# Query splits of later batches spread over alternate groups on GpSimd, with the load queue waiting on the store DMAs' own semaphore

A Trainium2 kernel in raw Bass, reviewed for correctness before it was run.

## The reference

~~~python
import numpy as np
import jax
import jax.numpy as jnp
def _softmax(x, axis=-1):
    return jax.nn.softmax(x, axis=axis)
def _gelu(x):
    return jax.nn.gelu(x, approximate=True)
def _silu(x):
    return jax.nn.silu(x)
def _sigmoid(x):
    return jax.nn.sigmoid(x)
def _layernorm(x, axis=-1, eps=1e-05):
    m = jnp.mean(x, axis=axis, keepdims=True)
    v = jnp.var(x, axis=axis, keepdims=True)
    return (x - m) / jnp.sqrt(v + eps)
def _scatter_add(tgt, idx, src, axis=0):
    return tgt.at[idx].add(src)
def _segment_sum(src, seg, n):
    return jax.ops.segment_sum(src, seg, n)
kernel_name = 'mk_prb_d1_jaxref_r8_6c5516'
def setup_inputs(seed: int=0):
    np.random.seed(seed)
    _w = jnp.asarray
    def _L0_attn_setup():
        import jax, jax.numpy as jnp
        import numpy as np
        DIM, H, G = (128, 16, 4)
        HD = DIM // H
        HKV = H // G
        def rotate_half(x):
            return jnp.concatenate([-x[..., 1::2], x[..., ::2]], axis=-1)
        def rope_tables(seq_len, dim, dtype):
            inv_freq = 1.0 / 10000.0 ** (jnp.arange(0, dim, 2, dtype=jnp.float32) / dim)
            pos = jnp.arange(seq_len, dtype=jnp.float32)
            sinusoid = pos[:, None] * inv_freq[None, :]
            sin = jnp.concatenate([jnp.sin(sinusoid)] * 2, -1)
            cos = jnp.concatenate([jnp.cos(sinusoid)] * 2, -1)
            return (sin.astype(dtype)[None, :, None, :], cos.astype(dtype)[None, :, None, :])
        key = jax.random.key(seed)
        ks = jax.random.split(key, 9)
        s = 0.02
        return {'hidden_states': jax.random.normal(ks[0], (2, 256, DIM), jnp.float32), 'Wq': jax.random.normal(ks[1], (DIM, DIM), jnp.float32) * s, 'bq': jnp.zeros((DIM,), jnp.float32), 'Wk': jax.random.normal(ks[2], (DIM // G, DIM), jnp.float32) * s, 'bk': jnp.zeros((DIM // G,), jnp.float32), 'Wv': jax.random.normal(ks[3], (DIM // G, DIM), jnp.float32) * s, 'bv': jnp.zeros((DIM // G,), jnp.float32), 'Wo': jax.random.normal(ks[4], (DIM, DIM), jnp.float32) * s, 'bo': jnp.zeros((DIM,), jnp.float32)}
    _L0_attn_in = _L0_attn_setup()
    def _L0_ffn_setup():
        import jax, jax.numpy as jnp
        import numpy as np
        DIM = 128
        HIDDEN = 384
        SCALE = 1.0 / 127.0
        def _dequant(w_int, dtype):
            return w_int.astype(dtype) * jnp.asarray(SCALE, dtype)
        key = jax.random.key(seed)
        k_x, k_g, k_u, k_d = jax.random.split(key, 4)
        x = jax.random.normal(k_x, (4, 256, DIM), dtype=jnp.float32)
        w_gate = jax.random.randint(k_g, (HIDDEN, DIM), -127, 128, dtype=jnp.int32)
        w_up = jax.random.randint(k_u, (HIDDEN, DIM), -127, 128, dtype=jnp.int32)
        w_down = jax.random.randint(k_d, (DIM, HIDDEN), -127, 128, dtype=jnp.int32)
        return {'x': x, 'w_gate': w_gate, 'w_up': w_up, 'w_down': w_down}
    _L0_ffn_in = _L0_ffn_setup()
    _d = {'L0_attn_hidden_states': _L0_attn_in['hidden_states'], 'L0_attn_Wq': _L0_attn_in['Wq'], 'L0_attn_bq': _L0_attn_in['bq'], 'L0_attn_Wk': _L0_attn_in['Wk'], 'L0_attn_bk': _L0_attn_in['bk'], 'L0_attn_Wv': _L0_attn_in['Wv'], 'L0_attn_bv': _L0_attn_in['bv'], 'L0_attn_Wo': _L0_attn_in['Wo'], 'L0_attn_bo': _L0_attn_in['bo'], 'L0_ffn_w_gate': _L0_ffn_in['w_gate'], 'L0_ffn_w_up': _L0_ffn_in['w_up'], 'L0_ffn_w_down': _L0_ffn_in['w_down']}
    _x0 = _d['L0_attn_hidden_states']
    _d['L0_attn_hidden_states'] = jax.random.normal(jax.random.fold_in(jax.random.key(seed), 1), (4, 1024, 128), dtype=_x0.dtype)
    del _x0
    return _d
def reference(L0_attn_hidden_states, L0_attn_Wq, L0_attn_bq, L0_attn_Wk, L0_attn_bk, L0_attn_Wv, L0_attn_bv, L0_attn_Wo, L0_attn_bo, L0_ffn_w_gate, L0_ffn_w_up, L0_ffn_w_down):
    def _L0_attn_ref(hidden_states, Wq, bq, Wk, bk, Wv, bv, Wo, bo):
        import jax, jax.numpy as jnp
        import numpy as np
        DIM, H, G = (128, 16, 4)
        HD = DIM // H
        HKV = H // G
        def rotate_half(x):
            return jnp.concatenate([-x[..., 1::2], x[..., ::2]], axis=-1)
        def rope_tables(seq_len, dim, dtype):
            inv_freq = 1.0 / 10000.0 ** (jnp.arange(0, dim, 2, dtype=jnp.float32) / dim)
            pos = jnp.arange(seq_len, dtype=jnp.float32)
            sinusoid = pos[:, None] * inv_freq[None, :]
            sin = jnp.concatenate([jnp.sin(sinusoid)] * 2, -1)
            cos = jnp.concatenate([jnp.cos(sinusoid)] * 2, -1)
            return (sin.astype(dtype)[None, :, None, :], cos.astype(dtype)[None, :, None, :])
        b, t, _ = hidden_states.shape
        q = (hidden_states @ Wq.T + bq).reshape(b, t, H, HD)
        k = (hidden_states @ Wk.T + bk).reshape(b, t, HKV, HD)
        v = (hidden_states @ Wv.T + bv).reshape(b, t, HKV, HD)
        sin, cos = rope_tables(t, HD, q.dtype)
        q = q * cos + rotate_half(q) * sin
        k = k * cos + rotate_half(k) * sin
        k = jnp.repeat(k, G, axis=2)
        v = jnp.repeat(v, G, axis=2)
        scale = 1.0 / jnp.sqrt(jnp.float32(HD)).astype(q.dtype)
        scores = jnp.einsum('bthd,bshd->btsh', q, k) * scale
        probs = jax.nn.softmax(scores, axis=2)
        context = jnp.einsum('btsh,bshd->bthd', probs, v).reshape(b, t, DIM)
        return context @ Wo.T + bo
    def _L0_ffn_ref(x, w_gate, w_up, w_down):
        import jax, jax.numpy as jnp
        import numpy as np
        DIM = 128
        HIDDEN = 384
        SCALE = 1.0 / 127.0
        def _dequant(w_int, dtype):
            return w_int.astype(dtype) * jnp.asarray(SCALE, dtype)
        wg = _dequant(w_gate, x.dtype)
        wu = _dequant(w_up, x.dtype)
        wd = _dequant(w_down, x.dtype)
        gate = jnp.einsum('bsd,hd->bsh', x, wg)
        up = jnp.einsum('bsd,hd->bsh', x, wu)
        h = jax.nn.silu(gate) * up
        return jnp.einsum('bsh,dh->bsd', h, wd)
    x = L0_attn_hidden_states
    xn = _layernorm(x, axis=-1)
    x = x + _L0_attn_ref(xn, L0_attn_Wq, L0_attn_bq, L0_attn_Wk, L0_attn_bk, L0_attn_Wv, L0_attn_bv, L0_attn_Wo, L0_attn_bo) + _L0_ffn_ref(xn, L0_ffn_w_gate, L0_ffn_w_up, L0_ffn_w_down)
    return x
_drawn_inputs = setup_inputs
def setup_inputs(seed=0):
    import zlib
    import numpy as np
    out = dict(_drawn_inputs(seed))
    spreads = {'L0_attn_bq': (0.0, 2.0),
     'L0_attn_bk': (0.0, 2.0),
     'L0_attn_bv': (0.0, 2.0),
     'L0_attn_bo': (0.0, 2.0)}
    factors = {'L0_attn_Wq': 64.0, 'L0_attn_Wk': 64.0, 'L0_attn_Wv': 64.0, 'L0_attn_Wo': 64.0}
    for name, (base, spread) in spreads.items():
        noise = np.random.default_rng([zlib.crc32(name.encode()), seed]).standard_normal(out[name].shape)
        drawn = base * np.exp(spread * noise) if base else spread * noise
        out[name] = jnp.asarray(drawn.astype(out[name].dtype))
    for name, factor in factors.items():
        out[name] = (out[name] * factor).astype(out[name].dtype)
    return out
~~~

## The kernel before

This version passed the check below.

Parts that the change does not touch are left out, as marked.

~~~python
from contextlib import ExitStack
import concourse.bass as bass
from concourse import mybir
F32 = mybir.dt.float32
BF16 = mybir.dt.bfloat16
I32 = mybir.dt.int32
ALU = mybir.AluOpType
ACT = mybir.ActivationFunctionType
AX = mybir.AxisListType
B, T, D = 4, 1024, 128
H, G = 16, 4
HD = D // H
KV = H // G
HID = 384
P = 128
W = 512
NT = T // P
NTT = B * NT
NG = B * KV
PARTS = 3
BLOCKS = ((0, 1), (0, 0), (0, 2), (1, 0), (1, 1), (2, 0))
MAX_ROW = len(BLOCKS) * HD
SCORE_ROW = MAX_ROW + PARTS
E_ROWS = 64
PAIRS = G // 2
NH = T // W
HT = NT // NH
STEPS = NH * NT
HW = W // 2
SLOTS = 2
HU = G * HT * 2
AU = NH * HU
PER = AU // STEPS
LEAD = 48
S_BANKS = 3
RING = 4
FIRST_RING = 3
SG = G * STEPS
CH = T * B // NG
CT = CH // P
FC = HID // P
VC = 32
SCALE = HD ** -0.5
DEQUANT = 1.0 / 127.0
EPS = 1e-5
C_S0, C_Q, C_K = 0, 2 * D, 4 * D
C_V = C_K + 2 * 32
C_O = C_V + 32
C_ALL = C_O + D
B_S0, B_S1, B_Q, B_V = 0, 2, 4, 6
Q_ROWS = P - HD * KV
PROJECTED = (1, 0, 2, 3)
assert len(PROJECTED) == B
PE_XN, PE_S1, PE_V, PE_VT, PE_Q = (3, 5, 7, 9), (11, 13, 15, 17), (19, 21), (23, 24), tuple(range(26, 42, 2))
NEG_BEHIND = HU + 1
MAX, GATE, UP, DOWN, NEG_T, CTX, STAGE, PROJ = "max", "gate", "up", "down", "neg_T", "ctx", "stage", "proj"
JOB_AT = {1: (DOWN, 0), 2: (DOWN, 1), 3: (GATE, 0), 4: (UP, 0), 5: (NEG_T, 1), 6: (GATE, 1), 7: (UP, 1), 8: (CTX, 0),
          10: (GATE, 2), 11: (UP, 2), 13: (NEG_T, 0), 16: (CTX, 1)}
FOR_NEXT = ((GATE, 0), (UP, 0), (GATE, 1), (UP, 1), (GATE, 2), (UP, 2), (NEG_T, 0))
MIDDLE = (GATE, UP, DOWN, PROJ)
OUTS = 2 * B
def output_steps(u):
    return {9: (STAGE, u), 12: (PROJ, 2 * u), 14: (PROJ, 2 * u + 1)}
OUT_AT = {KV * (b + 1) + 1 + h: output_steps(2 * b + h) for b in range(B - 1) for h in range(2)}
OUT_AT[NG - 1] = output_steps(OUTS - 2)
def ahead(jobs):
    return 2 if jobs and jobs[0][0] in MIDDLE else 3
def step_order(g, s):
    units = [(MAX, n) for n in range(PER * s + LEAD, PER * (s + 1) + LEAD) if g < NG - 1 or n < AU]
    jobs = [JOB_AT[s]] if s in JOB_AT and (g < NG - 1 or JOB_AT[s] not in FOR_NEXT) else []
    jobs += [OUT_AT[g][s]] if g in OUT_AT and s in OUT_AT[g] else []
    n = ahead(jobs)
    return units[:n] + jobs + units[n:]
def group_order(g):
    if g < 0:
        return [(MAX, AU + LEAD + i) for i in range(PER)]
    order = [o for s in range(1, STEPS + (g < NG - 1)) for o in step_order(g, s)]
    if g == NG - 1:
        order += [JOB_AT[STEPS], (STAGE, OUTS - 1), (PROJ, 2 * OUTS - 2), (PROJ, 2 * OUTS - 1)]
    return order
def ring_slots(g):
    return sum(len(group_order(k)) for k in range(g))
def unit(a):
    h, r = divmod(a, AU // NH)
    return h, (1, 0, 3, 2)[r % G], r // (2 * G), r // G % 2
def score_bank(u):
    return u % S_BANKS if u < SG - 1 else 1
def score_before(u):
    return max(v for v in range(-SG, u) if score_bank(v % SG) == score_bank(u))
def attention_swiglu(nc, x, wf, wi, biases, bo, tables, identity, out):
    q_rows = nc.dram_tensor("q_rows", (NG, G, len(BLOCKS), HD, T), BF16, kind="Internal").ap()
    k_rows = nc.dram_tensor("k_rows", (NG, len(BLOCKS), HD, T), BF16, kind="Internal").ap()
    with ExitStack() as ctx:
        def sb(name, shape, dt=F32):
            return ctx.enter_context(nc.sbuf_tensor(name, shape, dt))
        def sem(name):
            return ctx.enter_context(nc.semaphore(name))
# ... lines 98 to 108 left out
        xn_T = sb("xn_T", [P, B * T])
        ctx_all = sb("ctx_all", [P, NT, NG, G * HD])
        v_all = sb("v_all", [P, NT, NG, HD])
        v_grp = [sb(f"v_grp{i}", [P, NT, VC]) for i in range(2)]
        qa = [sb(f"qa{i}", [P, PAIRS, T], BF16) for i in range(2)]
# ... lines 114 to 139 left out
        rot, res = (ctx_all[:, i * NT // 2:(i + 1) * NT // 2, :, :].rearrange("p t g c -> p (t g c)")[:, 0:T]
                    for i in range(2))
        part = sb("part", [P, 2, PARTS, T], BF16)
        v_T = sb("v_T", [P, T])
        raw = [sb("raw0", [P, 2, T])[:, :, :],
               xn[:, 0:2, :, :].rearrange("p n t d -> p n (t d)"),
               xn[:, 2:4, :, :].rearrange("p n t d -> p n (t d)"), sb("raw", [P, 2, T])[:, :, :]]
        ctx_T = v_T
        acc_ps = ctx.enter_context(nc.psum_tensor("acc_ps", [P, W], F32))
        banks = ctx.enter_context(nc.psum_tensor("banks", [P, S_BANKS + RING, W], F32))
        s_ps = banks[:, 0:4, :].rearrange("p (n h) w -> p n h w", n=2)
        xnt_banks = (banks[:, 0, :], acc_ps[:, :])
        def bank(slot):
            return banks[:, S_BANKS + (slot + PER) % RING, :]
        def first_bank(slot):
            return banks[:, 4 + (slot - LEAD - 1) % FIRST_RING, :]
        def first_slot(a):
            return a + (a > NEG_BEHIND)
        x_in = sems("x_in", B)
        w_in = sem("w_in")
        const_in = sem("const_in")
        ffn_in = sem("ffn_in")
        ones_set = sem("ones_set")
        ones_done = sem("ones_done")
        stat = sem("stat")
        sd_done = sem("sd_done")
        newton = sem("newton")
        rstd_done = sem("rstd_done")
        xn_done = sem("xn_done")
        xn_done_act = sem("xn_done_act")
        xn_done_pool = sem("xn_done_pool")
        xnt_ps = sem("xnt_ps")
        xnt_done = sem("xnt_done")
        proj_ps = sem("proj_ps")
        rope_mul = sem("rope_mul")
        rope_sum = sem("rope_sum")
        part_hi = sem("part_hi")
        part_res = sem("part_res")
        part_mid = sem("part_mid")
        part_lo = sem("part_lo")
        q_ps = sem("q_ps")
        raw_done = sem("raw_done")
        q_step = sem("q_step")
        q_dma = sem("q_dma")
        q_stored = sem("q_stored")
        k_stored = sems("k_stored")
        q_first = sem("q_first")
        q_stored_too = sems("q_stored_too")
        vt_ps = sem("vt_ps")
        vt_done = sem("vt_done")
        v_ps = sem("v_ps")
        v_done = sem("v_done")
        w_done = sem("w_done")
        id_done = sem("id_done")
        bo_added = sem("bo_added")
        qa_loaded = sems("qa_loaded")
        qc_loaded = sems("qc_loaded")
        v_grp_done = sem("v_grp_done")
        a_ready = sem("a_ready")
        max_done = sem("max_done")
        row_done = sem("row_done")
        neg_step = sem("neg_step")
        neg_T_ps = sem("neg_T_ps")
        neg_T_done = sem("neg_T_done")
        neg_loaded = sem("neg_loaded")
        scores_ready = sem("scores_ready")
        exp_done = sem("exp_done")
        pv_done = sem("pv_done")
        acc_copied = sem("acc_copied")
        ffn_up = sem("ffn_up")
        gu_done = sem("gu_done")
        gated_done = sem("gated_done")
        hid_done = sem("hid_done")
        ffn_down = sem("ffn_down")
        y_done = sem("y_done")
        ctx_ps = sem("ctx_ps")
        rec_done = sem("rec_done")
        normed = sem("normed")
        ctx_T_ps = sem("ctx_T_ps")
        ctx_T_done = sem("ctx_T_done")
        o_ps = sem("o_ps")
        o_done = sem("o_done")
        out_stored = sem("out_stored")
        NEG = 4
        NEG_ROWS = PARTS * PAIRS * HT
        Q_STEPS = 7
        DMAS = 16 * 2 * 2
        DMAS_C = 16 * 2 * (NH + 1)
        BLOCK_DMAS = 16 * len(BLOCKS)
# ... lines 229 to 238 left out
        HALF = [slice(h * W, (h + 1) * W) for h in range(2)]
        @block.sync
        def _(sp):
            for b in range(B):
                sp.dma_start(y_all[:, b * NT:(b + 1) * NT, :],
                             x[b].rearrange("(t p) d -> p t d", p=P)).then_inc(x_in[b], 16)
            def load_k(g, k_buf, loaded):
                for e in range(2):
                    sp.dma_start(k_buf[e * E_ROWS:e * E_ROWS + MAX_ROW, :],
                                 k_rows[g].rearrange("b d t -> (b d) t")).then_inc(loaded, 16)
            def load_q(g, q_buf, loaded):
                for e in range(2):
                    heads = q_rows[g].rearrange("(a e) b d t -> e (b d) a t", e=2)[e]
                    rows = slice(e * E_ROWS, e * E_ROWS + MAX_ROW)
                    if q_buf in qa:
                        sp.dma_start(q_buf[rows, :, :], heads).then_inc(loaded, 16)
                    else:
                        for h in range(NH):
                            sp.dma_start(q_buf[rows, h, :, :], heads[:, :, h * W:(h + 1) * W]).then_inc(loaded, 16)
            def load_parts(g, q_buf, k_buf, loaded):
                load_k(g, k_buf, loaded)
                load_q(g, q_buf, loaded)
            def load_neg(g, h, par):
                sp.wait_ge(neg_T_done, NH * g + h + 1)
                for e in range(2):
                    rows = qc[par][e * E_ROWS + MAX_ROW:e * E_ROWS + SCORE_ROW, h, :, :]
                    sp.dma_start(rows.rearrange("n a c -> n (a c)"),
                                 neg_max_T[e * NEG_ROWS:(e + 1) * NEG_ROWS, :]).then_inc(neg_loaded, 16)
            def store_k(g, rows, slot, n, stored):
                for i, (c, _) in enumerate(BLOCKS):
                    if c == n:
                        sp.dma_start(k_rows[g, i, :, :], part[rows, slot, n, :]).then_inc(stored, 16)
            def store_q(g, rows, slot, n, stored):
                for i, (_, c) in enumerate(BLOCKS):
                    if c == n:
                        sp.dma_start(q_rows[g, :, i, :, :].rearrange("g j d t -> (g j) d t"),
                                     part[rows, slot, n, :]).then_inc(stored, 16)
            ready = (part_hi, part_mid, part_lo)
            for n in range(PARTS):
                sp.wait_ge(ready[n], 2)
                store_k(slice(0, KV), slice(Q_ROWS, P), 0, n, k_stored[0])
            sp.wait_ge(k_stored[0], BLOCK_DMAS)
            load_k(0, ka[0], qa_loaded[0])
            sp.wait_ge(q_first, BLOCK_DMAS)
            load_q(0, qa[0], qa_loaded[0])
            sp.wait_ge(ones_set, 4)
            load_parts(0, qc[0], kc[0], qc_loaded[0])
            for n in range(PARTS):
                store_q(slice(1, KV - 1), slice(G * HD, Q_ROWS), 0, n, q_stored_too[0])
            sp.wait_ge(q_stored_too[0], BLOCK_DMAS)
            load_parts(1, qa[1], ka[1], qa_loaded[1])
            load_neg(0, 0, 0)
            def group(g, par, left):
                if left > 1:
                    sp.wait_ge(pv_done, STEPS * g + SLOTS)
                    load_parts(g + 1, qc[1 - par], kc[1 - par], qc_loaded[1 - par])
                load_neg(g, 1, par)
                if g == 0:
                    sp.wait_ge(q_step, Q_STEPS)
                    for n in range(PARTS):
                        store_k(slice(KV, NG), slice(P - Q_ROWS, P), 1, n, k_stored[1])
                        store_q(slice(KV - 1, KV), slice(0, P - Q_ROWS), 1, n, q_stored_too[1])
                if g == 1:
                    sp.wait_ge(k_stored[1], BLOCK_DMAS)
                    sp.wait_ge(q_stored_too[1], BLOCK_DMAS)
                if left > 2:
                    sp.wait_ge(a_ready, AU * (g + 1))
                    load_parts(g + 2, qa[par], ka[par], qa_loaded[par])
                if left > 1:
                    load_neg(g + 1, 0, 1 - par)
            for g in range(NG):
                group(g, g % 2, min(3, NG - g))
            for u in range(2 * OUTS):
                sp.wait_ge(o_done, u + 1)
                sp.dma_start(out[u // 4, (u % 4) * HW:(u % 4 + 1) * HW, :].rearrange("(t p) d -> p t d", p=P),
                             y_all[:, u * HT // 2:(u + 1) * HT // 2, :]).then_inc(out_stored, 16)
            sp.wait_ge(out_stored, 16 * 2 * OUTS)
        @block.gpsimd
        def _(pool):
            for i in range(2):
                for e in range(2):
                    nc.gpsimd.memset(kc[i][e * E_ROWS + 32:(e + 1) * E_ROWS, :], 1.0).then_inc(ones_set, 1)
            pool.wait_ge(ones_set, 4)
            pool.sem_inc(q_stored, 1)
            pool.sem_inc(hid_done, FC)
            pool.wait_ge(rstd_done, 2)
            normalise(pool, nc.gpsimd, 1, xn_done_pool)
            for n, made in enumerate((part_hi, part_mid, part_lo)):
                pool.wait_ge(made, 2)
                for i, (_, c) in enumerate(BLOCKS):
                    if c == n:
                        pool.dma_start(q_rows[0:1, :, i, :, :].rearrange("g j d t -> (g j) d t"),
                                       part[0:G * HD, 0, n, :]).then_inc(q_first, 16)
            pool.wait_ge(rstd_done, 3)
            normalise(pool, nc.gpsimd, 2, xn_done_pool)
            def split_later(i):
                slot, n = (i + 1) % 2, Q_STEPS * i
                rows, twin = (raw[i][:, k, :] for k in range(2))
                pool.wait_ge(raw_done, 2 * PROJECTED.index(i) + 2)
                nc.gpsimd.tensor_tensor(rows, rows, rope[:, 0, :], ALU.mult).then_inc(q_step, 1)
                nc.gpsimd.tensor_tensor(twin, twin, rope[:, 1, :], ALU.mult).then_inc(q_step, 1)
                pool.wait_ge(q_step, n + 2)
                nc.gpsimd.tensor_tensor(rows, rows, twin, ALU.add).then_inc(q_step, 1)
                if i in (1, 2):
                    pool.wait_ge(k_stored[i - 1], BLOCK_DMAS)
                    pool.wait_ge(q_stored_too[i - 1], BLOCK_DMAS)
                    pool.wait_ge(q_first, BLOCK_DMAS)
                pool.wait_ge(q_step, n + 3)
                nc.gpsimd.tensor_copy(part[:, slot, 0, :], rows).then_inc(q_step, 1)
                pool.wait_ge(q_step, n + 4)
                nc.gpsimd.tensor_tensor(twin, rows, part[:, slot, 0, :], ALU.subtract).then_inc(q_step, 1)
                pool.wait_ge(q_step, n + 5)
                nc.gpsimd.tensor_copy(part[:, slot, 1, :], twin).then_inc(q_step, 1)
                pool.wait_ge(q_step, n + 6)
                nc.gpsimd.tensor_tensor(part[:, slot, 2, :], twin, part[:, slot, 1, :],
                                        ALU.subtract).then_inc(q_step, 1)
                pool.wait_ge(q_step, n + 7)
            def by_e(tile):
                return tile.rearrange("p (e c) -> p e c", e=2)
            def split_max(g, h):
                n = NEG * (NH * g + h)
                rows = by_e(row_max[:, h, :])
                pool.wait_ge(row_done, NH * g + h + 1)
                pool.wait_ge(neg_T_ps, NH * g + h)
                nc.gpsimd.tensor_tensor(neg_max[:, 0:2, 0, :], rows, by_e(nought[:, :]), ALU.add)\
                    .then_inc(neg_step, 1)
                pool.wait_ge(neg_step, n + 1)
                nc.gpsimd.tensor_tensor(by_e(rest[:, :]), rows, neg_max[:, 0:2, 0, :], ALU.subtract)\
                    .then_inc(neg_step, 1)
                pool.wait_ge(neg_step, n + 2)
                nc.gpsimd.tensor_tensor(neg_max[:, 0:2, 1, :], by_e(rest[:, :]), by_e(nought[:, :]), ALU.add)\
                    .then_inc(neg_step, 1)
                pool.wait_ge(neg_step, n + 3)
                nc.gpsimd.tensor_tensor(neg_max[:, 0:2, 2, :], by_e(rest[:, :]), neg_max[:, 0:2, 1, :],
                                        ALU.subtract).then_inc(neg_step, 1)
            pool.wait_ge(const_in, 48)
            def copy_v(g, par):
                nc.gpsimd.tensor_copy(v_grp[par][:, :, 0:HD], v_all[:, :, g, :]).then_inc(v_grp_done, 1)
            def hidden(g, c):
                n = FC * g + c
                if c == 0:
                    pool.wait_ge(ffn_down, CT * (g + 1))
                pool.wait_ge(gu_done, 3 * (n + 1))
                nc.gpsimd.tensor_tensor(gated[:, c, :], gu[:, c, 0:CH], gu[:, c, CH:2 * CH],
                                        ALU.mult).then_inc(gated_done, 1)
                pool.wait_ge(gated_done, 2 * n + 1)
                nc.gpsimd.tensor_tensor(th[:, c, :], th[:, c, :], gated[:, c, :], ALU.mult).then_inc(gated_done, 1)
                pool.wait_ge(gated_done, 2 * n + 2)
                nc.gpsimd.tensor_tensor(hid[:, c, :], th[:, c, :], gated[:, c, :], ALU.add).then_inc(hid_done, 1)
            for c in range(FC):
                hidden(0, c)
            pool.wait_ge(xn_done, 2)
            pool.wait_ge(xn_done_act, 1)
            for b in range(B):
                nc.gpsimd.tensor_tensor(y_all[:, b * NT:(b + 1) * NT, :], y_all[:, b * NT:(b + 1) * NT, :],
                                        bo_sb[:, :].unsqueeze(1).to_broadcast([P, NT, D]),
                                        ALU.add).then_inc(bo_added, 1)
            pool.wait_ge(ones_done, 2)
            pool.wait_ge(v_done, 1)
            copy_v(0, 0)
            copy_v(1, 1)
            pool.wait_ge(neg_step, NEG)
            split_later(0)
            def later(b):
                split_later(b)
                for i, (_, n) in enumerate(BLOCKS):
                    pool.dma_start(q_rows[b * KV:(b + 1) * KV, :, i, :, :].rearrange("g j d t -> (g j) d t"),
                                   part[:, (b + 1) % 2, n, :]).then_inc(q_dma, 16)
                pool.wait_ge(q_dma, BLOCK_DMAS * b)
                pool.sem_inc(q_stored, 2)
            def group(g, par):
                split_max(g, 1)
                if g + 1 < NG:
                    hidden(g + 1, 0)
                    hidden(g + 1, 1)
                    split_max(g + 1, 0)
                    hidden(g + 1, 2)
                if g + 1 < B:
                    later(g + 1)
                if g + 2 < NG:
                    pool.wait_ge(pv_done, STEPS * (g + 1) + SLOTS)
                    copy_v(g + 2, par)
            for g in range(NG):
                group(g, g % 2)
        @block.scalar
        def _(act):
            act.dma_start(ident[:, :], identity).then_inc(w_in, 16)
            act.dma_start(wf_sb[:, :], wf).then_inc(w_in, 16)
            act.dma_start(bias_sb[:, :], biases).then_inc(const_in, 16)
            act.dma_start(rope[:, :, :], tables).then_inc(const_in, 16)
            act.dma_start(bo_sb[:, :], bo.partition_broadcast(P)).then_inc(const_in, 16)
            act.dma_start(wi_sb[:, :], wi).then_inc(ffn_in, 16)
            act.sem_inc(exp_done, G)
            def root(tiles, n):
                act.wait_ge(stat, n)
                nc.scalar.activation(sd[:, tiles], ve[:, tiles], ACT.Sqrt).then_inc(sd_done, 1)
            def copy_xn_T(b):
                for h in range(2):
                    act.wait_ge(xnt_ps, 2 * b + h + 1)
                    nc.scalar.activation(xn_T[:, b * T + h * W:b * T + (h + 1) * W], xnt_banks[h],
                                         ACT.Copy).then_inc(xnt_done, 1)
            def split_high(h):
                act.wait_ge(rope_sum, h + 1)
                nc.scalar.activation(part[:, 0, 0, HALF[h]], rot[:, HALF[h]], ACT.Copy).then_inc(part_hi, 1)
            def split_mid(h):
                act.wait_ge(part_res, h + 1)
                nc.scalar.activation(part[:, 0, 1, HALF[h]], res[:, HALF[h]], ACT.Copy).then_inc(part_mid, 1)
            def copy_later(i, n):
                col = (B_Q if i else B_S1) + n
                act.wait_ge(q_ps, 2 * PROJECTED.index(i) + n + 1)
                nc.scalar.activation(raw[i][:, n, :], s_ps[:, n, :, :].rearrange("p a c -> p (a c)"), ACT.Identity,
                                     bias=bias_sb[:, col:col + 1]).then_inc(raw_done, 1)
            def copy_neg(g, h, ps):
                act.wait_ge(neg_T_ps, NH * g + h + 1)
                nc.scalar.activation(neg_max_T[:, :], ps.bitcast(BF16)[0:PARTS * G * HT, 0:P],
                                     ACT.Copy, scale=-1.0).then_inc(neg_T_done, 1)
            def copy_ctx_T(u, ps):
                if u > 1:
                    act.wait_ge(o_ps, 2 * (u - 1))
                act.wait_ge(ctx_T_ps, u + 1)
                nc.scalar.activation(ctx_T[:, (u % 2) * W:(u % 2 + 1) * W], ps, ACT.Copy).then_inc(ctx_T_done, 1)
            def exps(g, s, heads):
                for j in heads:
# ... lines 462 to 504 left out
            exps(0, 0, range(G))
            def group(g, left):
                slot = ring_slots(g)
                for s in range(1, STEPS + (left > 1)):
                    after = (g + (s + 1) // STEPS, (s + 1) % STEPS)
                    more = s + 1 < STEPS or left > 1
                    todo = step_order(g, s)
                    n_ahead = ahead([o for o in todo if o[0] != MAX])
# ... lines 513 to 532 left out
                    if s % NT == NT - 1:
                        act.wait_ge(pv_done, STEPS * g + s + 1 + SLOTS)
                        nc.scalar.activation(acc_sb[:, s // NT, :], acc_ps[:, :], ACT.Copy).then_inc(acc_copied, 1)
                if left == 1:
                    copy_ctx_T(OUTS - 1, bank(slot + 1))
            exps(0, 1, range(G))
            for g in range(NG):
                group(g, min(3, NG - g))
        @block.vector
        def _(dve):
            dve.sem_inc(normed, 1)
            dve.sem_inc(acc_copied, 1)
            for i in range(2):
                nc.vector.memset(v_grp[i][:, :, :], 0.0)
# ... lines 547 to 614 left out
            def reduce_max(g, a, ps):
                dve.wait_ge(a_ready, AU * g + a + 1)
                h, j, t, k = unit(a % AU)
                col = (j % 2 * PAIRS + j // 2) * HT + t
                nc.vector.tensor_reduce(out=mx[:, h, col, k:k + 1], in_=ps, op=ALU.max,
# ... lines 620 to 630 left out
            def split_first(step):
                rows = row_max[:, 0, :].rearrange("p (e c) -> p e c", e=2)
                left = rest[:, :].rearrange("p (e c) -> p e c", e=2)
                dve.wait_ge(row_done, 1)
                if step > 0:
                    dve.wait_ge(neg_step, step)
                if step == 0:
                    made = nc.vector.tensor_copy(neg_max[:, 0:2, 0, :], rows)
                elif step == 1:
                    made = nc.vector.tensor_tensor(left, rows, neg_max[:, 0:2, 0, :], ALU.subtract)
                elif step == 2:
                    made = nc.vector.tensor_copy(neg_max[:, 0:2, 1, :], left)
                else:
                    made = nc.vector.tensor_tensor(neg_max[:, 0:2, 2, :], left, neg_max[:, 0:2, 1, :], ALU.subtract)
                made.then_inc(neg_step, 1)
            for a in range(LEAD):
                if a == HU - 1:
                    reduce_max(0, a, first_bank(first_slot(a)))
# ... lines 649 to 653 left out
            def add_ffn(g, t, ps):
                dve.wait_ge(bo_added, g // KV + 1)
                dve.wait_ge(ffn_down, CT * (g + 1) + t + 1)
                chunk = y_all[:, CT * g + t, :]
# ... lines 658 to 679 left out
            def group(g, order):
                for slot, (kind, n) in enumerate(order, ring_slots(g)):
                    if kind == MAX:
                        maximum(g, n, bank(slot))
                    else:
                        job(g, slot, kind, n)
            for i in range(PER):
                maximum(0, LEAD + i, bank(i - PER))
            for g in range(NG):
                group(g, group_order(g))
        @block.tensor
        def _(pe):
            pe.sem_inc(pv_done, SLOTS)
            pe.sem_inc(ffn_down, CT)
            pe.wait_ge(w_in, 32)
            def transpose_xn(b, h):
# ... lines 696 to 699 left out
                else:
                    pe.wait_ge(xn_done_pool, b)
                if b == 1 and h == 0:
                    pe.wait_ge(rope_mul, 1)
                if b >= 1:
                    pe.wait_ge(xnt_done, 2 * b + h - 1)
                if b == 2 and h == 0:
                    pe.wait_ge(raw_done, 1)
                for t in range(HT):
# ... lines 709 to 733 left out
            def max_unit(par, a, ps):
                h, j, t, k = unit(a)
                t += h * HT
                rows = slice(j % 2 * E_ROWS, j % 2 * E_ROWS + MAX_ROW)
                nc.tensor.matmul(ps, qa[par][rows, j // 2, t * P:(t + 1) * P],
                                 ka[par][rows, k * W:(k + 1) * W], start=True, stop=True).then_inc(a_ready, 1)
            def transpose_neg(g, h, ps):
                pe.wait_ge(neg_step, NEG * (NH * g + h + 1))
# ... lines 742 to 744 left out
            def scores(g, par, s, j):
                kt, h = s % NT, s // NT
                u = G * s + j
                if kt == 0 and j == 0:
                    pe.wait_ge(neg_loaded, (NH * g + h + 1) * 2 * 16)
                pe.wait_ge(exp_done, SG * g + score_before(u) + 1 + G)
                rows = slice(j % 2 * E_ROWS, j % 2 * E_ROWS + SCORE_ROW)
                nc.tensor.matmul(banks[:, score_bank(u), :], kc[par][rows, kt * P:(kt + 1) * P],
                                 qc[par][rows, h, j // 2, :], start=True, stop=True).then_inc(scores_ready, 1)
            def ffn_in(chunk, n, c, ps):
                nc.tensor.matmul(ps, w_ffn[:, n * HID + c * P:n * HID + (c + 1) * P],
# ... lines 756 to 760 left out
            pe.wait_ge(qa_loaded[0], DMAS)
            for a in range(LEAD):
                if a < FC:
                    pe.wait_ge(gu_done, 3 * (a + 1))
# ... lines 765 to 839 left out
            def transpose_stage(u, ps):
                b, h = u // 2, u % 2
                pe.wait_ge(normed, NH * (KV * b + KV - 1) + h + 2)
                for t in range(HT):
                    last = nc.tensor.transpose(ps[:, t * P:(t + 1) * P],
                                               ctx_all[:, h * HT + t, b * KV:(b + 1) * KV, :]
                                               .rearrange("p g c -> p (g c)"), ident[:, :])
                last.then_inc(ctx_T_ps, 1)
# ... lines 848 to 854 left out
            def bank_left(g, kind, n):
                if kind == MAX:
                    pe.wait_ge(max_done, AU * g + n + 1)
                elif kind == GATE:
                    pe.wait_ge(gu_done, 3 * (FC * (g + 1) + n) + 2)
# ... lines 860 to 867 left out
                elif kind == STAGE:
                    pe.wait_ge(ctx_T_done, n + 1)
                elif kind == PROJ:
                    pe.wait_ge(o_done, n + 1)
            def take(g, par, slot, order, before):
                if slot >= RING:
                    bank_left(g, *order[slot - RING])
                else:
                    bank_left(g - 1, *before[slot - RING])
                kind, n = order[slot]
                ps = bank(ring_slots(g) + slot)
                if kind == MAX:
                    max_unit(par if n < AU else 1 - par, n % AU, ps)
                elif kind == GATE:
                    ffn_in(g + 1, 0, n, ps[:, 0:CH])
                elif kind == UP:
                    ffn_in(g + 1, 1, n, ps[:, 0:CH])
                elif kind == DOWN:
                    ffn_down_proj(g, n, ps)
                elif kind == NEG_T:
                    transpose_neg(g + 1 - n, n, ps)
                elif kind == CTX:
                    transpose_context(g, n, ps)
                elif kind == STAGE:
                    transpose_stage(n, ps)
                elif kind == PROJ:
                    project_out(n, ps)
            def next_scores(g, pair, par, s, j):
                s += 1
                if s == STEPS and j == 0:
                    if par == 0:
                        pe.wait_ge(qc_loaded[1], (pair + 1) * DMAS_C)
                    else:
                        pe.wait_ge(qc_loaded[0], (pair + 2) * DMAS_C)
                scores(g + s // STEPS, par if s < STEPS else 1 - par, s % STEPS, j)
            def group(g, pair, par, left):
                order, before = group_order(g), group_order(g - 1)
                slot = 0
                for s in range(1, STEPS + (left > 1)):
                    if PER * s + LEAD == AU and left > 1:
                        if par == 0:
                            pe.wait_ge(qa_loaded[1], (pair + 1) * DMAS)
                        else:
                            pe.wait_ge(qa_loaded[0], (pair + 2) * DMAS)
                    if PER * (s + 1) + LEAD == AU and left > 2:
                        pe.wait_ge(q_stored, pair + 1)
                    todo = step_order(g, s)
                    units = [o for o in todo if o[0] == MAX]
                    more = s + 1 < STEPS or left > 1
                    jobs_at = ahead([o for o in todo if o[0] != MAX]) if units else G - 2
                    for j in range(G):
                        if j == jobs_at:
                            for _ in range(len(todo) - len(units)):
                                take(g, par, slot, order, before)
                                slot += 1
                        if units:
                            take(g, par, slot, order, before)
                            slot += 1
                        if more:
                            next_scores(g, pair, par, s, j)
                    weigh(g + s // STEPS, par if s < STEPS else 1 - par, s % STEPS)
                for slot in range(slot, len(order)):
                    take(g, par, slot, order, before)
            for i in range(PER):
                if i > 0:
                    pe.wait_ge(max_done, LEAD + i - FIRST_RING)
                if i == PER - 1:
                    weigh(0, 0, 0)
                max_unit(0, LEAD + i, bank(i - PER))
                scores(0, 0, 1, i)
            for g in range(NG):
                group(g, g // 2, g % 2, min(3, NG - g))
_INS = ["x", "wf", "wi", "biases", "bo", "tables", "identity"]
def kernel(**inputs):
    import numpy as np
    import concourse.bacc as bacc
    from concourse.bass_utils import run_bass_kernel_spmd
    p = "L0_attn_"
    a = {k: np.asarray(v) for k, v in inputs.items()}
    half = [1, 3, 5, 7, 0, 2, 4, 6]
    q_rows = [h * HD + r for h in range(H) for r in half]
    k_rows = [h * HD + r for h in range(KV) for r in half]
    wq, wk, wv, wo = (a[p + n] for n in ("Wq", "Wk", "Wv", "Wo"))
    bq, bk, bv = (a[p + n] for n in ("bq", "bk", "bv"))
    first, first_rotated = (np.concatenate([q[:Q_ROWS], k]) for q, k in ((wq, wk), (wq[q_rows], wk[k_rows])))
    wf = np.concatenate([first.T, first_rotated.T, wq.T, wq[q_rows].T, wk.T, wk[k_rows].T, wv.T, wo.T], axis=1)
    down = a["L0_ffn_w_down"].T.reshape(FC, P, D).transpose(1, 0, 2).reshape(P, FC * D)
    wi = np.concatenate([a["L0_ffn_w_gate"].T, a["L0_ffn_w_up"].T, down], axis=1)
    b_q = [bq, bq[q_rows]]
    b_k = [bk, bk[k_rows]]
    biases = np.stack([np.concatenate([q[:Q_ROWS], k]) for q, k in zip(b_q, b_k)]
                      + [np.concatenate([q[Q_ROWS:]] + [k] * (B - 1)) for q, k in zip(b_q, b_k)]
                      + b_q + [np.tile(bv, B)], axis=1)
    freq = (np.float32(1.0) / np.float32(10000.0) ** (np.arange(0, HD, 2, dtype=np.float32) / np.float32(HD)))
    angle = np.arange(T, dtype=np.float32)[None, :] * freq.astype(np.float32)[:, None]
    cos = np.tile(np.cos(angle), (P // len(freq), 1))
    sin = np.tile(np.concatenate([-np.sin(angle), np.sin(angle)], axis=0), (P // HD, 1))
# ... lines 965 to 971 left out
    aps = [nc.dram_tensor(n, v.shape, mybir.dt.from_np(v.dtype), kind="ExternalInput").ap() for n, v in arrays.items()]
    out = nc.dram_tensor("out_0", (B, T, D), F32, kind="ExternalOutput").ap()
# ... lines 974 to 977 left out
~~~

## The change

The rotation and three-way bf16 split of the query rows for batches 1 to 3 ran as one block at the end of GpSimd groups 0, 1 and 2, then stalled GpSimd until the stores landed. This version cuts each split into rotate, high and low stages, interleaves them with the SwiGLU products and maximum splits, and moves the batches to groups 0, 2 and 4 through `LATER_IN`. GpSimd no longer waits for its stores, and the `q_stored` relay through TensorE is dropped. The sync queue instead waits on `q_dma` just before it first loads a batch's rows, and batch 3 waits on `q_dma` before it reuses its slot of `part`.

~~~diff
--- before.py
+++ after.py
@@ -49,8 +49,9 @@
 C_ALL = C_O + D
 B_S0, B_S1, B_Q, B_V = 0, 2, 4, 6
 Q_ROWS = P - HD * KV
 PROJECTED = (1, 0, 2, 3)
+LATER_IN = {0: 1, 2: 2, 4: 3}
 assert len(PROJECTED) == B
 PE_XN, PE_S1, PE_V, PE_VT, PE_Q = (3, 5, 7, 9), (11, 13, 15, 17), (19, 21), (23, 24), tuple(range(26, 42, 2))
 NEG_BEHIND = HU + 1
 MAX, GATE, UP, DOWN, NEG_T, CTX, STAGE, PROJ = "max", "gate", "up", "down", "neg_T", "ctx", "stage", "proj"
@@ -180,9 +181,8 @@
         q_ps = sem("q_ps")
         raw_done = sem("raw_done")
         q_step = sem("q_step")
         q_dma = sem("q_dma")
-        q_stored = sem("q_stored")
         k_stored = sems("k_stored")
         q_first = sem("q_first")
         q_stored_too = sems("q_stored_too")
         vt_ps = sem("vt_ps")
@@ -302,8 +302,10 @@
                     sp.wait_ge(k_stored[1], BLOCK_DMAS)
                     sp.wait_ge(q_stored_too[1], BLOCK_DMAS)
                 if left > 2:
                     sp.wait_ge(a_ready, AU * (g + 1))
+                    if (g + 2) % KV == 0:
+                        sp.wait_ge(q_dma, BLOCK_DMAS * ((g + 2) // KV))
                     load_parts(g + 2, qa[par], ka[par], qa_loaded[par])
                 if left > 1:
                     load_neg(g + 1, 0, 1 - par)
             for g in range(NG):
@@ -318,9 +320,8 @@
             for i in range(2):
                 for e in range(2):
                     nc.gpsimd.memset(kc[i][e * E_ROWS + 32:(e + 1) * E_ROWS, :], 1.0).then_inc(ones_set, 1)
             pool.wait_ge(ones_set, 4)
-            pool.sem_inc(q_stored, 1)
             pool.sem_inc(hid_done, FC)
             pool.wait_ge(rstd_done, 2)
             normalise(pool, nc.gpsimd, 1, xn_done_pool)
             for n, made in enumerate((part_hi, part_mid, part_lo)):
@@ -330,23 +331,31 @@
                         pool.dma_start(q_rows[0:1, :, i, :, :].rearrange("g j d t -> (g j) d t"),
                                        part[0:G * HD, 0, n, :]).then_inc(q_first, 16)
             pool.wait_ge(rstd_done, 3)
             normalise(pool, nc.gpsimd, 2, xn_done_pool)
-            def split_later(i):
-                slot, n = (i + 1) % 2, Q_STEPS * i
+            def rotate_later(i):
+                n = Q_STEPS * i
                 rows, twin = (raw[i][:, k, :] for k in range(2))
                 pool.wait_ge(raw_done, 2 * PROJECTED.index(i) + 2)
                 nc.gpsimd.tensor_tensor(rows, rows, rope[:, 0, :], ALU.mult).then_inc(q_step, 1)
                 nc.gpsimd.tensor_tensor(twin, twin, rope[:, 1, :], ALU.mult).then_inc(q_step, 1)
                 pool.wait_ge(q_step, n + 2)
+            def high_later(i):
+                slot, n = (i + 1) % 2, Q_STEPS * i
+                rows, twin = (raw[i][:, k, :] for k in range(2))
                 nc.gpsimd.tensor_tensor(rows, rows, twin, ALU.add).then_inc(q_step, 1)
                 if i in (1, 2):
                     pool.wait_ge(k_stored[i - 1], BLOCK_DMAS)
                     pool.wait_ge(q_stored_too[i - 1], BLOCK_DMAS)
                     pool.wait_ge(q_first, BLOCK_DMAS)
+                if i == 3:
+                    pool.wait_ge(q_dma, BLOCK_DMAS)
                 pool.wait_ge(q_step, n + 3)
                 nc.gpsimd.tensor_copy(part[:, slot, 0, :], rows).then_inc(q_step, 1)
                 pool.wait_ge(q_step, n + 4)
+            def low_later(i):
+                slot, n = (i + 1) % 2, Q_STEPS * i
+                rows, twin = (raw[i][:, k, :] for k in range(2))
                 nc.gpsimd.tensor_tensor(twin, rows, part[:, slot, 0, :], ALU.subtract).then_inc(q_step, 1)
                 pool.wait_ge(q_step, n + 5)
                 nc.gpsimd.tensor_copy(part[:, slot, 1, :], twin).then_inc(q_step, 1)
                 pool.wait_ge(q_step, n + 6)
@@ -397,25 +406,32 @@
             pool.wait_ge(v_done, 1)
             copy_v(0, 0)
             copy_v(1, 1)
             pool.wait_ge(neg_step, NEG)
-            split_later(0)
-            def later(b):
-                split_later(b)
+            rotate_later(0)
+            high_later(0)
+            low_later(0)
+            def store_later(b):
                 for i, (_, n) in enumerate(BLOCKS):
                     pool.dma_start(q_rows[b * KV:(b + 1) * KV, :, i, :, :].rearrange("g j d t -> (g j) d t"),
                                    part[:, (b + 1) % 2, n, :]).then_inc(q_dma, 16)
-                pool.wait_ge(q_dma, BLOCK_DMAS * b)
-                pool.sem_inc(q_stored, 2)
             def group(g, par):
                 split_max(g, 1)
+                batch = LATER_IN.get(g)
                 if g + 1 < NG:
                     hidden(g + 1, 0)
+                if batch:
+                    rotate_later(batch)
+                if g + 1 < NG:
                     hidden(g + 1, 1)
+                if batch:
+                    high_later(batch)
+                if g + 1 < NG:
                     split_max(g + 1, 0)
                     hidden(g + 1, 2)
-                if g + 1 < B:
-                    later(g + 1)
+                if batch:
+                    low_later(batch)
+                    store_later(batch)
                 if g + 2 < NG:
                     pool.wait_ge(pv_done, STEPS * (g + 1) + SLOTS)
                     copy_v(g + 2, par)
             for g in range(NG):
@@ -908,10 +924,8 @@
                         if par == 0:
                             pe.wait_ge(qa_loaded[1], (pair + 1) * DMAS)
                         else:
                             pe.wait_ge(qa_loaded[0], (pair + 2) * DMAS)
-                    if PER * (s + 1) + LEAD == AU and left > 2:
-                        pe.wait_ge(q_stored, pair + 1)
                     todo = step_order(g, s)
                     units = [o for o in todo if o[0] == MAX]
                     more = s + 1 < STEPS or left > 1
                     jobs_at = ahead([o for o in todo if o[0] != MAX]) if units else G - 2
~~~

## The check

The check is the build for the chip, then a run in the instruction-level simulator with its race detector on. The run must end, and the outputs must be finite and agree with the reference within bounds. The ways it can end:

A. it passes
B. a data race: two accesses to the same memory (SBUF, PSUM or DRAM) that nothing orders, a PSUM bank conflict among them
C. a semaphore race: a wait that different increments can meet, or an increment or clear that is not ordered with a wait and can change what the wait sees
D. deadlock or hang: instructions wait on each other for ever, whether the build finds the cycle, the simulator stops, or the run times out
E. NaN or inf turns up in an output or on the way
F. wrong values: finite, but they differ from the reference by more than the check allows
G. a read of memory that was never written or still holds another tile's data, or an access out of bounds
H. the build refuses the kernel: no space, an operand or instruction that the hardware rules do not allow, or a check of the builder such as low-precision accumulation
I. the chip stops the program with an error

## The review, before the run

**Constants.** `HU` is 32, `AU` 64, `STEPS` 16, `PER` 4 and `BLOCK_DMAS` 96. `store_later` runs for batches 1, 2 and 3 in GpSimd groups 0, 2 and 4. Each run issues six DMAs that add 16 to `q_dma`, for a total of 288.

**Split arithmetic: safe.** Batch i takes `q_step` values from 7i+1 to 7i+7, and batches run in order 0, 1, 2, 3. `rotate_later` ends on n+2, `high_later` on n+4 and `low_later` on n+7. Each stage therefore starts with its inputs complete, and the stores start after the last split.
- The code inserted between stages uses `gated`, `th`, `hid`, `rest` and `neg_max`. In the lines shown, none of these is `raw` or `part`.
- `raw_done` thresholds are unchanged.

**Store to load through `q_rows`: the threshold is right as a total.** Sync waits at g = 2, 6 and 10 for 96, 192 and 288, before `load_parts` for groups 4, 8 and 12. Later loads of the same batch follow in sync's program order, the `qc` loads included. Removing the wait in `tensor` loses no other visible ordering.

**Deadlock: none found.** Sync group 2 needs GpSimd group 0, sync group 6 needs GpSimd group 2, and sync group 10 needs GpSimd group 4. None of those GpSimd groups depends on the waiting load. `high_later(2)` needs `k_stored[1]` and `q_stored_too[1]`, which sync stores in its group 0.

**Slots of `part`.** Batch 1 uses slot 0, batch 2 slot 1 and batch 3 slot 0. Batches 1 and 2 wait on separate, complete semaphores for the earlier readers. Batch 3 relies on `pool.wait_ge(q_dma, BLOCK_DMAS)`.

**Least trusted: partial thresholds on the single `q_dma`.** The old code had `pool.wait_ge(q_dma, BLOCK_DMAS * b)` before the next batch could issue. At most one batch was then in flight, and 96·b could only mean that batch b had landed. That wait is gone.

Could batch 2's stores be ordered after batch 1's completion some other way?
- GpSimd group 2 reaches `store_later(2)` after `split_max(3, 0)` and `hidden(3, 2)`.
- Those need group 3's first-half maxima and its third gate/up pair. TensorE produces both in group 2, around steps 4 to 11.
- - The maxima use `qa[1]`, loaded for group 3 in sync group 1, before any `q_dma` wait.
- TensorE first depends on the group 4 load in group 3 at step 4, where `PER * s + LEAD == AU`. That is after the point that releases `store_later(2)`.

So nothing orders batch 2's increments after sync's wait for 96 or after batch 1's last increment. Five finished DMAs of batch 1 and one of batch 2 also make 80 + 16 = 96. If early engine completions of batch 2 fill the count, sync could read unfinished rows of group 4, and batch 3 could overwrite slot 0 during a read.

The same holds for 192 in sync group 6. Batch 3 issues in GpSimd group 4 after a wait for only 96, so its increments can stand in for batch 2's.

Sharing the GpSimd queue does not help. The Trainium skill's "DMA: Bandwidth & Descriptors" says that DMAs through one queue do not complete in order, and that two in-flight DMAs on one semaphore can satisfy a wait meant for the first. In simulated time batch 1 probably lands long before batch 2 issues, so the values would likely be right. A detector that judges ordering should still object.

The rest of the kernel avoids this pattern. `x_in`, `k_stored` and `q_stored_too` are arrays, and `q_first` is waited on only at its total. `neg_loaded` has each load observed by TensorE before the next is released.

**Numerics, shapes, build: safe.** Operations, access patterns and tile sizes are the same as before.

Chances: A 21%, B 9%, C 64%, D 2%, E 0.5%, F 1.5%, G 1%, H 0.5%, I 0.5%.

Forecast: C.

## The result

The version failed with a semaphore race.

~~~text
SemaphoreRace: Pool (I-646) increments semaphore 128:q_dma from 96 to 112 and is not ordered after SP (I-155)'s wait for it >= 96, which can be met by Pool (I-545) (incremented it to 16), Pool (I-546) (incremented it to 32), Pool (I-547) (incremented it to 48), Pool (I-548) (incremented it to 64), Pool (I-549) (incremented it to 80), Pool (I-550) (incremented it to 96) and also by Pool (I-546) (incremented it to 32), Pool (I-547) (incremented it to 48), Pool (I-548) (incremented it to 64), Pool (I-549) (incremented it to 80), Pool (I-550) (incremented it to 96) and this update: on hardware the wait may pass after either.
~~~

## The repair

A later version passed the same check. Against the failing version:

~~~diff
--- before.py
+++ after.py
@@ -175,19 +175,19 @@
         rope_mul = sem("rope_mul")
         rope_sum = sem("rope_sum")
         part_hi = sem("part_hi")
         part_res = sem("part_res")
         part_mid = sem("part_mid")
         part_lo = sem("part_lo")
         q_ps = sem("q_ps")
         raw_done = sem("raw_done")
         q_step = sem("q_step")
-        q_dma = sem("q_dma")
+        q_dma = sems("q_dma", B)
         k_stored = sems("k_stored")
         q_first = sem("q_first")
         q_stored_too = sems("q_stored_too")
         vt_ps = sem("vt_ps")
         vt_done = sem("vt_done")
         v_ps = sem("v_ps")
         v_done = sem("v_done")
         w_done = sem("w_done")
         id_done = sem("id_done")
@@ -298,19 +298,19 @@
                     for n in range(PARTS):
                         store_k(slice(KV, NG), slice(P - Q_ROWS, P), 1, n, k_stored[1])
                         store_q(slice(KV - 1, KV), slice(0, P - Q_ROWS), 1, n, q_stored_too[1])
                 if g == 1:
                     sp.wait_ge(k_stored[1], BLOCK_DMAS)
                     sp.wait_ge(q_stored_too[1], BLOCK_DMAS)
                 if left > 2:
                     sp.wait_ge(a_ready, AU * (g + 1))
                     if (g + 2) % KV == 0:
-                        sp.wait_ge(q_dma, BLOCK_DMAS * ((g + 2) // KV))
+                        sp.wait_ge(q_dma[(g + 2) // KV], BLOCK_DMAS)
                     load_parts(g + 2, qa[par], ka[par], qa_loaded[par])
                 if left > 1:
                     load_neg(g + 1, 0, 1 - par)
             for g in range(NG):
                 group(g, g % 2, min(3, NG - g))
             for u in range(2 * OUTS):
                 sp.wait_ge(o_done, u + 1)
                 sp.dma_start(out[u // 4, (u % 4) * HW:(u % 4 + 1) * HW, :].rearrange("(t p) d -> p t d", p=P),
                              y_all[:, u * HT // 2:(u + 1) * HT // 2, :]).then_inc(out_stored, 16)
@@ -342,19 +342,19 @@
             def high_later(i):
                 slot, n = (i + 1) % 2, Q_STEPS * i
                 rows, twin = (raw[i][:, k, :] for k in range(2))
                 nc.gpsimd.tensor_tensor(rows, rows, twin, ALU.add).then_inc(q_step, 1)
                 if i in (1, 2):
                     pool.wait_ge(k_stored[i - 1], BLOCK_DMAS)
                     pool.wait_ge(q_stored_too[i - 1], BLOCK_DMAS)
                     pool.wait_ge(q_first, BLOCK_DMAS)
                 if i == 3:
-                    pool.wait_ge(q_dma, BLOCK_DMAS)
+                    pool.wait_ge(q_dma[1], BLOCK_DMAS)
                 pool.wait_ge(q_step, n + 3)
                 nc.gpsimd.tensor_copy(part[:, slot, 0, :], rows).then_inc(q_step, 1)
                 pool.wait_ge(q_step, n + 4)
             def low_later(i):
                 slot, n = (i + 1) % 2, Q_STEPS * i
                 rows, twin = (raw[i][:, k, :] for k in range(2))
                 nc.gpsimd.tensor_tensor(twin, rows, part[:, slot, 0, :], ALU.subtract).then_inc(q_step, 1)
                 pool.wait_ge(q_step, n + 5)
                 nc.gpsimd.tensor_copy(part[:, slot, 1, :], twin).then_inc(q_step, 1)
@@ -407,19 +407,19 @@
             copy_v(0, 0)
             copy_v(1, 1)
             pool.wait_ge(neg_step, NEG)
             rotate_later(0)
             high_later(0)
             low_later(0)
             def store_later(b):
                 for i, (_, n) in enumerate(BLOCKS):
                     pool.dma_start(q_rows[b * KV:(b + 1) * KV, :, i, :, :].rearrange("g j d t -> (g j) d t"),
-                                   part[:, (b + 1) % 2, n, :]).then_inc(q_dma, 16)
+                                   part[:, (b + 1) % 2, n, :]).then_inc(q_dma[b], 16)
             def group(g, par):
                 split_max(g, 1)
                 batch = LATER_IN.get(g)
                 if g + 1 < NG:
                     hidden(g + 1, 0)
                 if batch:
                     rotate_later(batch)
                 if g + 1 < NG:
                     hidden(g + 1, 1)
~~~

## Why

**The fault.** `store_later` puts three batches of stores on one semaphore:

`part[:, (b + 1) % 2, n, :]).then_inc(q_dma, 16)`

Sync then waits on a running total of it:

`sp.wait_ge(q_dma, BLOCK_DMAS * ((g + 2) // KV))`

Such a total names one batch only if no later batch can start before the earlier one has landed. The old `later(b)` ensured that with `pool.wait_ge(q_dma, BLOCK_DMAS * b)` right after each batch. The change removed that line, and nothing took over its ordering.

**The numbers.** `BLOCK_DMAS` is 16 · 6 = 96. The only wait by SP for 96 on `q_dma` is the one in sync's group 2, where (2 + 2) // 4 = 1. I-545 to I-550 raise the semaphore from 0 to 96, so they are the six stores of batch 1. I-646, from 96 to 112, is the first store of batch 2.

The message gives two sets that reach 96: all six stores of batch 1, or I-546 to I-550 plus I-646. If early engine completions of batch 2 fill the count, sync goes on to `load_parts(g + 2, ...)` while a store of batch 1 may still be writing `q_rows`.

**Why I-646 is not ordered after the wait.** GpSimd issues it in group 2, after `split_max(3, 0)` and `hidden(3, 2)`. These need TensorE's group 2 only up to about step 11. In sync's group 2, `load_neg(3, 0, ...)` comes after the `q_dma` wait. TensorE first needs that load at step 15, for the scores of group 3. Step 11 comes earlier, so the dependency does not hold I-646 back.

**What the message does not list.** By the code, another wait is open in the same way. Sync's wait for 192 in group 6 comes after batch 3 may already have been issued. The message names one race, and no run shows this one.

**The repair.** `q_dma = sems("q_dma", B)` together with `.then_inc(q_dma[b], 16)` gives each batch its own semaphore. Each one used receives six increments of 16. The two waits, `sp.wait_ge(q_dma[(g + 2) // KV], BLOCK_DMAS)` and `pool.wait_ge(q_dma[1], BLOCK_DMAS)`, then ask for that semaphore's whole total. No subset of the six and no other batch can supply it.

This is a cure and not a silencing: a wait that passes now proves that the batch has landed. All four changed lines belong to it. `q_dma[0]` is never incremented or waited on, because batch 0 is stored under other semaphores.

The split into `rotate_later`, `high_later` and `low_later`, the `LATER_IN` placement and the dropped `q_stored` relay all stay in the version that passed. Apart from the wait inside `high_later`, none of them was changed. Putting back GpSimd's wait for each batch before the next is issued should also close the race, at the price of a possible stall (not run).

**Not settled.** The message shows batch 1 complete, at 96, when I-646 landed. No wrong data was seen in this run, and none can be inferred from it.

## On a chip

Harm is possible on a chip: sync could load rows of `q_rows` not yet written, or GpSimd could overwrite a slot of `part` still being read. The Trainium skill's "DMA: Bandwidth & Descriptors" says that a later DMA's early engine completions can fill an earlier one's count, and reports stale reads from this on trn2. By the code, a store of batch 1 would have to be outstanding for about two groups for the early load, and for nearly four for the overwrite, so the harm is probably rare; no chip run is shown.

## The review in hindsight

The forecast was right, and the cause it named is the one reported. The deciding step was to ask what the removed `pool.wait_ge(q_dma, BLOCK_DMAS * b)` had guaranteed, and then to look for another line that ordered batch 2's stores after batch 1's. Its sum "80 + 16 = 96" is the second set in the tool's message.

There is one gap in the ordering argument. "TensorE first depends on the group 4 load in group 3 at step 4" is true, but it looks at that load alone. What mattered was the first dependency on anything sync issues after the `q_dma` wait. That is `load_neg(g + 1, 0, 1 - par)`, which TensorE needs at step 15 of group 2 through `neg_loaded`. The conclusion stands only because step 15 still comes after step 11. Had the stores been released only after step 15, the review's check would have missed a real ordering.

On the slot reuse by batch 3 it named the right wait, `pool.wait_ge(q_dma, BLOCK_DMAS)`. It could have added that batch 2's six stores, already issued on the same engine, amount to 96 by themselves.

## What to carry to other kernels

When a change removes a wait to avoid a stall, ask whether that wait also kept a second batch of DMAs from being in flight on the same semaphore. For DMAs on one semaphore, a wait for a partial total is sound only if every later increment is ordered after the wait or after all the earlier increments. Otherwise give each batch its own semaphore and wait for its full total. To test for such an ordering, find the first thing another engine needs that is issued after the wait, small loads on the same queue included.
